# A change to a kernel

A Trainium2 kernel in raw Bass. Each change is traced through the code before it is run; then its result is given, and at the end why.

## The inputs

From the reference program:

~~~python
kernel_name = 'mk_gnn_preln_d4_gnn_r32_1f10a5'
~~~

The reference program's inputs, by name, type and shape:

~~~text
x: float32 [3125, 32]
src: int32 [53125]
dst: int32 [53125]
edge_attr_16: float32 [53125, 16]
edge_type_20: int32 [53125]
L0_gnn_V1: float32 [8, 32, 32]
L0_gnn_a1: float32 [20, 8]
L0_gnn_loop1: float32 [32, 32]
L0_gnn_b1: float32 [32]
L0_gnn_V2: float32 [8, 32, 32]
L0_gnn_a2: float32 [20, 8]
L0_gnn_loop2: float32 [32, 32]
L0_gnn_b2: float32 [32]
L2_gnn_W1f: float32 [80, 64]
L2_gnn_b1f: float32 [64]
L2_gnn_W2f: float32 [64, 32]
L2_gnn_b2f: float32 [32]
L2_gnn_W1b: float32 [80, 64]
L2_gnn_b1b: float32 [64]
L2_gnn_W2b: float32 [64, 32]
L2_gnn_b2b: float32 [32]
L2_gnn_W1n: float32 [64, 64]
L2_gnn_b1n: float32 [64]
L2_gnn_W2n: float32 [64, 32]
L2_gnn_b2n: float32 [32]
L3_gnn_Wq: float32 [32, 32]
L3_gnn_Wk: float32 [32, 32]
L3_gnn_Wv: float32 [32, 32]
L3_gnn_Wo: float32 [32, 32]
~~~

## The kernel

This version passes the check below. Parts that the changes do not touch are left out, as marked.

~~~python
from contextlib import ExitStack
import concourse.bass as bass
from concourse import mybir
ALU = mybir.AluOpType
ACT = mybir.ActivationFunctionType
F32 = mybir.dt.float32
BF16 = mybir.dt.bfloat16
F16 = mybir.dt.float16
I32 = mybir.dt.int32
U32 = mybir.dt.uint32
AX_X = mybir.AxisListType.X
P = 128
# ... lines 13 to 16 left out
F = 32
FE = 16
HID = 64
HEADS, DH = 4, 8
LN_EPS = 1e-5
NB = (N + P - 1) // P
NP_ = NB * P
# ... lines 24 to 26 left out
G = 8
BUFS = 5
T = ((E - NB) // P + NB + BUFS * G - 1) // (BUFS * G) * (BUFS * G)
ROUNDS = T // G // BUFS
ONE, DSTL, SRC, TYPE, REC = FE, FE + 1, FE + 2, FE + 3, FE + 4
SG = 5
SB = 5
# ... lines 34 to 37 left out
BANK = 512
class Steps:
    def __init__(self, eng, sem, base=0):
        self.eng, self.sem, self.base, self.count = eng, sem, base, 0
    def done(self, instruction):
        instruction.then_inc(self.sem, 1)
        self.count += 1
        self.eng.wait_ge(self.sem, self.base + self.count)
# ... lines 46 to 59 left out
def top(x):
    v = x.bitcast(BF16)
    dims = " ".join(f"d{i}" for i in range(1, len(x.shape) - 1))
    v = v.rearrange(f"p {dims} (x two) -> p {dims} x two", two=2)
    return v[(slice(None),) * (len(x.shape)) + (1,)]
def split_parts(dve, v, x):
    v.done(dve.tensor_tensor(x[:, 1], x[:, 0], top(x[:, 0]), ALU.subtract))
    return dve.tensor_tensor(x[:, 2], x[:, 1], top(x[:, 1]), ALU.subtract)
def build(nc, a, out):
    ctx = ExitStack()
    def sb(stack, name, shape, dt=F32):
        return stack.enter_context(nc.sbuf_tensor(name, shape, dt))
    def ps(stack, name, shape, dt=F32):
        return stack.enter_context(nc.psum_tensor(name, shape, dt))
    taken = []
    def sem(stack, name):
        taken.append(stack.enter_context(nc.semaphore(name)))
        return taken[-1]
    def clear_semaphores():
# ... lines 79 to 85 stand in the diff
                        pool.sem_clear(range(first, n + 1))
                        first = following
        taken.clear()
    with ctx:
        d = {
# ... lines 91 to 96 stand in the diff
            "ident": sb(ctx, "ident", [P, P]),
            "identb": sb(ctx, "identb", [P, P], BF16),
            "iota": sb(ctx, "iota", [P, P]),
            "iotab": sb(ctx, "iota_bf16", [P, P], BF16),
            "ones": sb(ctx, "ones", [P, P]),
            "x": sb(ctx, "x_nodes", [P, NB * F]),
            "h": sb(ctx, "h_nodes", [P, NB * F]),
            "xc": sb(ctx, "x_centred", [P, NB * F]),
            "sq": sb(ctx, "x_squared", [P, NB * F]),
            "stat": sb(ctx, "ln_stats", [P, 4, NB]),
            "hT": sb(ctx, "h_transposed", [F + 1, NP_]),
            "dstl": sb(ctx, "dst_in_block", [P, T]),
            "dcol": sb(ctx, "dst_columns", [1, 2, T], I32),
            "last_tile": sb(ctx, "last_tiles", [1, NB], I32),
# ... lines 111 to 116 stand in the diff
                s["idx_msg"] = sb(first, "message_indices", [P, T], U32)
                sort_edges(nc, a, s, d, sb, ps, sem)
                relational_layers(nc, a, s, d, sb, ps, sem)
# ... lines 120 to 126 stand in the diff
def nodes_in(sp, tile, dram, signal):
    sp.dma_start(tile[:, 0:(NB - 1) * F].rearrange("p (b f) -> p b f", f=F),
                 dram[0:(NB - 1) * P, :].rearrange("(b p) f -> p b f", p=P)).then_inc(signal, 16)
    sp.dma_start(tile[0:LAST, (NB - 1) * F:NB * F], dram[(NB - 1) * P:N, :]).then_inc(signal, 16)
def sort_edges(nc, a, s, d, sb, ps, sem):
    with ExitStack() as st:
        stage = sb(st, "stage", [EP, EC, REC])
        dst = sb(st, "dst_in", [EP, EC], I32)
        src = sb(st, "src_in", [EP, EC], I32)
        typ = sb(st, "type_in", [EP, EC], I32)
        row = sb(st, "sorted_row", [EP, EC], U32)
        counts_ready = sem(st, "counts_ready")
        with ExitStack() as st2:
# ... lines 140 to 168 left out
            with nc.Block() as block:
                @block.sync
                def _(sp):
                    sp.dma_start(dst[:], a["dst"].rearrange("(p c) -> p c", p=EP)).then_inc(loaded, 16)
                    sp.dma_start(src[:], a["src"].rearrange("(p c) -> p c", p=EP)).then_inc(staged, 16)
                    sp.dma_start(typ[:], a["edge_type_20"].rearrange("(p c) -> p c", p=EP)).then_inc(staged, 16)
                    sp.dma_start(stage[:, :, 0:FE], a["edge_attr_16"].rearrange("(p c) f -> p c f", p=EP))\
                        .then_inc(staged, 16)
                    sp.wait_ge(recs, 2)
                    sp.dma_start(d["sorted"].rearrange("(p t) w -> p (t w)", p=P),
                                 s["rec"][:].rearrange("p t w -> p (t w)")).then_inc(pads, 16)
                    sp.wait_ge(staged, 48)
                    sp.wait_ge(pads, 16)
                @block.gpsimd
                def _(pool):
                    pool.memset(s["ident"][:], 0.0).then_inc(consts, 1)
# ... lines 185 to 187 left out
                    pool.iota(s["iota"][:], pattern=[[1, P]], base=0, channel_multiplier=0,
                              allow_small_or_imprecise_dtypes=True).then_inc(consts, 1)
                    pool.iota(s["iotab"][:], pattern=[[1, P]], base=0, channel_multiplier=0,
                              allow_small_or_imprecise_dtypes=True).then_inc(consts, 1)
                    pool.iota(tno[:], pattern=[[1, T]], base=0, channel_multiplier=0,
                              allow_small_or_imprecise_dtypes=True).then_inc(consts, 1)
                    pool.wait_ge(consts, 7)
                    for m in (s["ident"], s["identb"]):
                        pool.affine_select(out=m[:], in_=m[:], compare_op=ALU.not_equal, fill=1.0, base=0,
                                           pattern=[[-1, P]], channel_multiplier=1).then_inc(consts, 1)
                    pool.affine_select(out=below[:], in_=below[:], compare_op=ALU.is_ge, fill=1.0, base=0,
                                       pattern=[[-1, P]], channel_multiplier=1).then_inc(consts, 1)
# ... lines 200 to 203 left out
                def _(act):
                    act.wait_ge(staged, 48)
                    act.copy(stage[:, :, SRC], src[:])
                    act.copy(stage[:, :, TYPE], typ[:])
                @block.vector
                def _(dve):
# ... lines 210 to 254 left out
                    v.done(dve.tensor_scalar(dblk[:], pdb[0:1, 0:T], float(NB - 1), None, ALU.min))
                    dve.tensor_scalar(s["any_tile"][:], tiles[0:1, :], 1.0, None, ALU.min)
                    v.done(dve.tensor_scalar(tot[0:1, :], upto[0:1, :], -1.0, 0.0, ALU.add, ALU.max))
                    dve.tensor_scalar(s["last_tile"][:], tot[0:1, :], float(OW), None, ALU.mult)
                    dve.tensor_scalar(s["dcol"][:, 0, :], dblk[:], float(F), None, ALU.mult)
                    dve.tensor_scalar(s["dcol"][:, 1, :], dblk[:], 1.0, None, ALU.mult)
                @block.tensor
                def _(pe):
                    pe.wait_ge(consts, 10)
                    pe.wait_ge(counts_ready, 1)
                    pe.matmul(pcnt[:, 0:NB], s["ones"][0:EP, :], cnt[:], start=True, stop=True)
                    pe.matmul(pcnt[:, NB:2 * NB], below[0:EP, :], cnt[:], start=False, stop=True,
                              skip_group_check=True).then_inc(counts_ready, 1)
                    pe.wait_ge(cols, 1)
                    pe.matmul(pcol[0:NB, 0:1], upto[0:1, :], s["ones"][0:1, 0:1], start=True, stop=True)\
                        .then_inc(cols, 1)
                    pe.wait_ge(tmap, 1)
                    pe.matmul(pdb[0:1, 0:T], s["ones"][0:NB, 0:1], past[:], start=True, stop=True)\
                        .then_inc(tmap, 1)
        with ExitStack() as st2:
            sbuf = [sb(st2, f"scatter_rows{g}", [EP, SG, REC]) for g in range(SB)]
            ibuf = [sb(st2, f"scatter_index{g}", [EP, SG], U32) for g in range(SB)]
            sent = [sem(st2, f"scattered{g}") for g in range(SB)]
            rows_ready = sem(st2, "rows_ready")
            index_ready = sem(st2, "index_ready")
            go = sem(st2, "scatter_waits")
            W, load_weights, make_weights, w_ready = relation_weights(a, sb, sem, st2, 1)
            front = table_stage(nc, a, s, d, sb, ps, sem, st2, 1, W, w_ready)
            with nc.Block() as block:
                @block.gpsimd
                def _(pool):
                    make_weights(pool)
                    with pool.Fori(0, EC // (SG * SB)) as it:
                        for g in range(SB):
                            pool.wait_ge(rows_ready, it * SB + g + 1)
                            pool.sem_inc(go, 1)
                            pool.wait_ge(index_ready, it * SB + g + 1)
                            pool.sem_inc(go, 1)
                            for c in range(SG):
                                pool.indirect_dma_start(
                                    out=d["sorted"], out_offset=bass.IndirectOffsetOnAxis(ap=ibuf[g][:, c:c + 1], axis=0),
                                    in_=sbuf[g][:, c, :], in_offset=None).then_inc(sent[g], 16)
                    for g in range(SB):
                        pool.wait_ge(sent[g], 16 * SG * (EC // (SG * SB)))
                @block.scalar
                def _(act):
                    def copies(i, first):
                        for g in range(SB):
                            if not first:
                                act.wait_ge(sent[g], i * (16 * SG))
                            act.copy(sbuf[g][:], stage[:, bass.ds((i * SB + g) * SG, SG), :]).then_inc(rows_ready, 1)
                    copies(0, True)
                    front["act"](act)
                    with act.Fori(1, EC // (SG * SB)) as it:
                        copies(it, False)
                @block.vector
                def _(dve):
                    def copies(i, first):
                        for g in range(SB):
                            if not first:
                                dve.wait_ge(sent[g], i * (16 * SG))
                            dve.tensor_copy(ibuf[g][:], row[:, bass.ds((i * SB + g) * SG, SG)]).then_inc(index_ready, 1)
                    copies(0, True)
                    front["dve"](dve)
                    with dve.Fori(1, EC // (SG * SB)) as it:
                        copies(it, False)
                @block.tensor
                def _(pe):
                    front["pe"](pe)
                @block.sync
                def _(sp):
                    load_weights(sp)
                    front["sp"](sp)
    with ExitStack() as st:
        f = sb(st, "index_scratch", [P, T])
        back = sem(st, "records_back")
        vs = sem(st, "index_steps")
        with nc.Block() as block:
            @block.sync
            def _(sp):
                sp.dma_start(s["rec"][:].rearrange("p t w -> p (t w)"),
                             d["sorted"].rearrange("(p t) w -> p (t w)", p=P)).then_inc(back, 16)
            @block.vector
            def _(dve):
                v = Steps(dve, vs)
                dve.wait_ge(back, 16)
                v.done(dve.tensor_copy(s["dstl"][:], s["rec"][:, :, DSTL]))
                v.done(dve.tensor_copy(s["idx_src"][:], s["rec"][:, :, SRC]))
                v.done(dve.tensor_scalar(f[:], s["rec"][:, :, SRC], float(R), None, ALU.mult))
                v.done(dve.tensor_tensor(s["idx_msg"][:], f[:], s["rec"][:, :, TYPE], ALU.add))
# ... lines 345 to 356 left out
    v.done(dve.scalar_tensor_tensor(out=h3, in0=c3, scalar=0.0, in1=bc(3), op0=ALU.max, op1=ALU.mult))
# ... lines 358 to 375 left out
def relation_weights(a, sb, sem, st, layer):
# ... lines 377 to 381 left out
    def load(sp):
        sp.dma_start(V[:], a[f"L0_gnn_V{layer}"].rearrange("b i o -> i b o")).then_inc(w_in, 16)
        sp.dma_start(coef[:], a[f"L0_gnn_a{layer}"].rearrange("(z r) b -> z (r b)", z=1)
                     .to_broadcast([F, R * NBASIS])).then_inc(w_in, 16)
    def make(eng):
# ... lines 387 to 396 left out
        eng.sem_inc(w_ready, 1)
    return W, load, make, w_ready
def table_stage(nc, a, s, d, sb, ps, sem, st, layer, W, w_ready):
    half = R * F // 2
    y = [sb(st, f"message_rows{layer}{i}", [P, R * F]) for i in range(2)]
    pt = [ps(st, f"p_turn{layer}{i}", [P, BANK]) for i in range(2)]
    py = [[ps(st, f"p_message{layer}{i}{j}", [P, BANK]) for j in range(2)] for i in range(2)]
    x_in, x_zeroed = (sem(st, f"{n}{layer}") for n in ("x_in", "x_zeroed"))
    h_ready, vs, ln_var, ln_std = (sem(st, f"{n}{layer}") for n in ("h_ready", "vsteps", "ln_var", "ln_std"))
    turned, taken, made = (sem(st, f"{n}{layer}") for n in ("turned", "taken", "messages_made"))
# ... lines 407 to 419 left out
    def dve_part(dve):
# ... lines 421 to 426 left out
        dve.sem_inc(h_ready, 1)
# ... lines 428 to 433 left out
    def act_part(act):
        if layer == 1:
            norm_scalar(act, s, ln_var, ln_std)
        for b in range(NB):
# ... lines 438 to 440 left out
            act.copy(y[b % 2][:, half:2 * half], py[b % 2][1][:, 0:half]).then_inc(got[1], 1)
    def pe_part(pe):
        transpose_nodes(pe, s, pt, h_ready, turned, taken)
        pe.wait_ge(taken, TURNS)
# ... lines 445 to 451 left out
                last = pe.matmul(py[b % 2][j][:, 0:half], s["hT"][0:F, b * P:(b + 1) * P],
                                 w2[:, j * half:(j + 1) * half], start=True, stop=True)
            last.then_inc(made, 1)
    return {"sp": sp_part, "dve": dve_part, "act": act_part, "pe": pe_part}
def add_up_pass(nc, s, sb, ps, sem, name, table, index, init, finish):
    with ExitStack() as st:
        rows = [sb(st, f"{name}_rows{b}", [P, G, F]) for b in range(BUFS)]
# ... lines 459 to 465 stand in the diff
            @block.gpsimd
            def _(pool):
                if "pool" in parts:
                    parts["pool"](pool)
                with pool.Fori(0, ROUNDS) as i:
                    for b in range(BUFS):
                        pool.wait_ge(indexed, i * BUFS + b + 1)
                        pool.sem_inc(go, 1)
                        for t in range(G):
                            pool.indirect_dma_start(
                                out=rows[b][:, t, :], out_offset=None, in_=table,
                                in_offset=bass.IndirectOffsetOnAxis(ap=ibuf[b][:, t:t + 1], axis=0))\
                                .then_inc(gathered[b], 16)
            @block.vector
            def _(dve):
                with dve.Fori(0, ROUNDS) as i:
                    for b in range(BUFS):
                        g = i * BUFS + b
                        dve.wait_ge(used, g + 1)
                        dve.tensor_copy(ibuf[b][:], index[:, bass.ds(g * G, G)]).then_inc(indexed, 1)
                        for t in range(G):
                            last = dve.tensor_scalar(hot[b][:, t, :], s["iota"][:],
                                                     s["dstl"][:, bass.ds(g * G + t, 1)], None, ALU.is_equal)
                        last.then_inc(hot_ready, 1)
                if "dve" in parts:
                    parts["dve"](dve)
            @block.tensor
            def _(pe):
                pe.sem_inc(used, BUFS)
                parts["pe"](pe)
                regs = [pe.alloc_register(f"{name}_col{t}") for t in range(G)]
                with pe.Fori(0, ROUNDS) as i:
                    for b in range(BUFS):
                        g = i * BUFS + b
                        pe.load(regs, s["dcol"][0:1, 0, bass.ds(g * G, G)])
                        pe.wait_ge(hot_ready, g + 1)
                        pe.wait_ge(gathered[b], i * (16 * G) + 16 * G)
                        for t in range(G):
                            col = pe.snap(regs[t], min_val=0, max_val=(NB - 1) * F)
                            last = pe.matmul(acc[:, bass.ds(col, F)], hot[b][:, t, :], rows[b][:, t, :],
                                             start=False, stop=True, skip_group_check=True)
                        last.then_inc(used, 1)
# ... lines 508 to 510 left out
def clear_acc(pe, s, zeros, banks):
    for bank in banks:
        pe.matmul(bank, s["ones"][0:1, :], zeros[0:1, :], start=True, stop=True, skip_group_check=True)
def relational_layers(nc, a, s, d, sb, ps, sem):
    def layer(k, after, load=None, **more):
        with ExitStack() as st0:
            loop = sb(st0, f"w_loop{k}", [F + 1, F])
            loop_in = sem(st0, f"loop_in{k}")
            def init(st, acc):
# ... lines 520 to 525 left out
                def pe_part(pe):
                    pe.wait_ge(loop_in, 32)
                    for b in range(NB):
                        pe.matmul(acc[:, b * F:(b + 1) * F], s["hT"][:, b * P:(b + 1) * P], loop[:],
                                  start=(b * F % BANK == 0), stop=True, skip_group_check=True)
                return {"sp": sp_part, "pe": pe_part, **more}
            add_up_pass(nc, s, sb, ps, sem, f"rel{k}", d["messages"], s["idx_msg"], init, after)
# ... lines 533 to 537 left out
                def _(dve):
                    dve.tensor_scalar(s["h"][:], acc[:, 0:NB * F], 0.0, None, ALU.max)\
                        .then_inc(relu_done, 1)
                    dve.wait_ge(relu_done, 1)
                    front["dve"](dve)
# ... lines 543 to 545 left out
    with ExitStack() as st:
        relu_done = sem(st, "relu_done")
        W, load_weights, make_weights, w_ready = relation_weights(a, sb, sem, st, 2)
        layer(1, after_first, load=load_weights, dve=make_weights)
    layer(2, lambda st, acc: residual_norm(nc, s, d, sb, ps, sem, "a", acc))
def residual_norm(nc, s, d, sb, ps, sem, tag, acc):
    with ExitStack() as st:
        vs, ln_var, ln_std, h_ready, h_out = (sem(st, f"{n}_{tag}") for n in
                                              ("res_steps", "ln_var", "ln_std", "h_ready", "h_out"))
        with nc.Block() as block:
            @block.vector
            def _(dve):
                v = Steps(dve, vs)
                v.done(dve.tensor_tensor(s["x"][:], acc[:, 0:NB * F], s["x"][:], ALU.add))
                norm_vector(dve, s, v, ln_var, ln_std)
                dve.sem_inc(h_ready, 1)
            @block.scalar
            def _(act):
                norm_scalar(act, s, ln_var, ln_std)
            @block.sync
            def _(sp):
                sp.wait_ge(h_ready, 1)
# ... lines 568 to 588 stand in the diff
def flow_front(nc, a, s, sb, sem, st):
    f = {
        "W1": sb(st, "flow_w1", [XW, 2 * HID]),
        "W2": sb(st, "flow_w2", [2 * HID, 2 * F]),
        "b2": sb(st, "flow_b2", [P, 2 * F]),
        "Wn1": sb(st, "node_w1", [2 * F, HID]),
        "bn1": sb(st, "node_b1", [HID, 1]),
        "Wn2": sb(st, "node_w2", [HID + 1, F]),
        "total": sb(st, "flow_total", [P, NB, 2 * F]),
        "zeros": sb(st, "flow_zeros", [1, BANK]),
        "iotaj": sb(st, "iota_j", [P, QJ], F16),
# ... lines 600 to 605 left out
    w_in, w_zero, steps, const = (sem(st, f"flow_{n}") for n in ("weights_in", "w2_zeroed", "front_steps", "iota_made"))
    def sp_part(sp):
        W1, W2, b2 = f["W1"], f["W2"], f["b2"]
        w1f, w1b = a["L2_gnn_W1f"], a["L2_gnn_W1b"]
        for rows, frm, bwd in ((0, F, 0), (F, 0, F)):
            sp.dma_start(W1[rows:rows + F, 0:HID], w1f[frm:frm + F, :]).then_inc(w_in, 16)
            sp.dma_start(W1[rows:rows + F, HID:2 * HID], w1b[bwd:bwd + F, :]).then_inc(w_in, 16)
# ... lines 613 to 616 left out
        sp.dma_start(b2[:, 0:F], to_row(a["L2_gnn_b2f"]).to_broadcast([P, F])).then_inc(w_in, 16)
        sp.dma_start(b2[:, F:2 * F], to_row(a["L2_gnn_b2b"]).to_broadcast([P, F])).then_inc(w_in, 16)
# ... lines 619 to 631 left out
        v.done(dve.tensor_copy(si[:], s["rec"][:, :, SRC]))
# ... lines 633 to 643 left out
    def pool_part(pool):
        pool.iota(f["iotaj"][:], pattern=[[1, QJ]], base=0, channel_multiplier=0,
                  allow_small_or_imprecise_dtypes=True).then_inc(const, 1)
    return f, {"sp": sp_part, "dve": dve_part, "pool": pool_part}
def flow_layer(nc, a, s, d, sb, ps, sem, front):
    G = 4
    rounds = T // G // BUFS
    stage = stages(rounds)
    with ExitStack() as st:
        W1, W2, b2, Wn1, bn1, Wn2, total, zeros, iotaj, srcj, qm = (
            front[n] for n in ("W1", "W2", "b2", "Wn1", "bn1", "Wn2", "total", "zeros", "iotaj", "srcj", "qm"))
        back = sb(st, "backward_sums", [P, QJ])
        accF = ps(st, "flow_acc_fwd", [P, 2 * BANK])
        accB = ps(st, "flow_acc_bwd", [P, 2 * BANK])
        with ExitStack() as st2:
            ibuf = [sb(st2, f"flow_index{b}", [P, G], U32) for b in range(BUFS)]
            hot = [sb(st2, f"flow_onehot{b}", [P, G, P], BF16) for b in range(BUFS)]
            X = [sb(st2, f"flow_x{b}", [P, G, XW]) for b in range(BUFS)]
            OT = sb(st2, "flow_onehot_turned", [P, G, P], BF16)
            hpart = sb(st2, "flow_h_parts", [P, 3, NB * F])
# ... lines 664 to 667 left out
            J = [sb(st2, f"flow_onehot_j{b}", [P, G, QJ], BF16) for b in range(BUFS)]
            pOT = ps(st2, "p_onehot_turned", [P, 2 * BANK], BF16)
            pXT = ps(st2, "p_x_turned", [P, BANK])
            pH = ps(st2, "p_hidden", [P, BANK])
            pQ = ps(st2, "p_dst_rows", [P, BANK])
            (h_parts, vs, indexed, hot_ready, used, go, ot_done, ot_copied, q_done, q_copied, ea_copied, xt_done,
             xt_copied, h_done, hid_ready, m_done, ms, msg_ready, m_taken) = (
                sem(st2, f"flow_{n}") for n in
# ... lines 676 to 682 stand in the diff
                    with pool.Fori(0, rounds) as i:
                        for b in range(BUFS):
                            pool.wait_ge(indexed, i * BUFS + b + 1)
                            pool.sem_inc(go, 1)
                            for t in range(G):
                                pool.indirect_dma_start(
                                    out=X[b][:, t, 0:F], out_offset=None, in_=d["nodes"],
                                    in_offset=bass.IndirectOffsetOnAxis(ap=ibuf[b][:, t:t + 1], axis=0))\
                                    .then_inc(gathered[b], 16)
                @block.vector
                def _(dve):
                    v = Steps(dve, vs)
                    v.done(dve.tensor_copy(hpart[:, 0], s["h"][:]))
                    split_parts(dve, v, hpart[:]).then_inc(h_parts, 1)
                    MS = 3
                    def indices_and_onehots(i, g, b):
                        dve.wait_ge(used, g + 1)
                        dve.tensor_copy(ibuf[b][:], s["idx_src"][:, bass.ds(g * G, G)]).then_inc(indexed, 1)
                        for t in range(G):
                            last = dve.tensor_scalar(hot[b][:, t, :], s["iotab"][:],
                                                     s["dstl"][:, bass.ds(g * G + t, 1)], None, ALU.is_equal)
                        last.then_inc(hot_ready, 1)
                    def source_onehot(g, b, t):
                        dve.tensor_scalar(J[b][:, t, :], iotaj[:], srcj[:, bass.ds(g * G + t, 1)], None, ALU.is_equal)
                    def messages(i, g, b):
                        dve.wait_ge(m_done, g + 1)
                        dve.tensor_tensor(M[b][:, 0], pH[:, 0:2 * G * F].rearrange("p (t f) -> p t f", f=2 * F),
                                          b2[:].unsqueeze(1).to_broadcast([P, G, 2 * F]), ALU.add).then_inc(m_taken, 1)
# ... lines 711 to 715 left out
                        dve.tensor_tensor(M[b][:, 1], M[b][:, 0], top(M[b][:, 0]), ALU.subtract).then_inc(ms, 1)
                        source_onehot(g, b, 2)
                        dve.wait_ge(ms, g * MS + 2)
                        dve.tensor_tensor(M[b][:, 2], M[b][:, 1], top(M[b][:, 1]), ALU.subtract).then_inc(ms, 1)
# ... lines 720 to 733 left out
                def _(act):
                    def edges(i, g, b):
                        act.wait_ge(xt_done, g + 1)
                        act.copy(X[b][:, :, 2 * F:XW], s["rec"][:, bass.ds(g * G, G), 0:FE + 1]).then_inc(ea_copied, 1)
                    def onehots(i, g, b):
                        act.wait_ge(ot_done, g + 1)
                        act.copy(OT[:].rearrange("p t e -> p (t e)"), pOT[:, 0:G * P]).then_inc(ot_copied, 1)
# ... lines 741 to 747 left out
                    def inputs(i, g, b):
                        act.wait_ge(xt_done, g + 1 + BUFS)
                        act.copy(XT[:], pXT[0:XW, :]).then_inc(xt_copied, 1)
# ... lines 751 to 758 left out
                def _(pe):
                    regs = [[pe.alloc_register(f"flow_col{b}{t}") for t in range(G)] for b in range(BUFS)]
                    def col(b, t):
# ... lines 762 to 829 left out
                sem(st2, f"node_{n}") for n in ("steps", "back_ready", "back_turned", "back_taken", "turned", "taken",
                                                "hidden_done", "hidden_ready", "out_done", "ln_var", "ln_std",
                                                "x_ready", "h_out"))
# ... lines 833 to 855 left out
                def _(act):
                    for c in range(TURNS):
                        n = min(4, NB - 4 * c) * P
                        act.wait_ge(h_done, c + 1)
                        act.activation(HT[0:HID, 4 * P * c:4 * P * c + n], po[0:HID, (c % 2) * BANK:(c % 2) * BANK + n],
                                       ACT.Relu, bias=bn1[:, 0:1]).then_inc(h_ready, 1)
                    norm_scalar(act, s, ln_var, ln_std)
                @block.gpsimd
                def _(pool):
                    pool.memset(HT[HID:HID + 1, :], 1.0).then_inc(x_ready, 1)
# ... lines 866 to 897 left out
def attention_layer(nc, a, s, d, out, sb, ps, sem):
    with ExitStack() as st:
# ... lines 900 to 906 left out
        with ExitStack() as st2:
# ... lines 908 to 910 left out
            pt = [ps(st2, f"p_att_turn{i}", [P, BANK]) for i in range(2)]
            pp = [ps(st2, f"p_att_qkv{i}", [P, BANK]) for i in range(2)]
            turned, taken, q_done, q_taken, kv_out, kv_taken, h_ready, pre = (
                sem(st2, f"att_{n}") for n in
                ("turned", "taken", "qkv_done", "q_taken", "kv_out", "kv_taken", "h_ready", "prepared"))
            with nc.Block() as block:
                @block.gpsimd
                def _(pool):
                    pool.memset(pick[:], 0.0).then_inc(pre, 1)
                    for k in range(3):
                        pool.wait_ge(pre, k + 1)
                        pool.affine_select(out=pick[:], in_=pick[:], compare_op=ALU.not_equal, fill=1.0,
                                           base=-k * G * HEADS, pattern=[[-1, G * HEADS], [0, P]],
                                           channel_multiplier=1).then_inc(pre, 1)
                    pool.memset(negb[:], NEG)
                @block.sync
                def _(sp):
                    for i, n in enumerate(("Wq", "Wk", "Wv")):
                        sp.dma_start(Wp[:, i * F:(i + 1) * F], a[f"L3_gnn_{n}"]).then_inc(w_in, 16)
                    sp.dma_start(Wo[:], a["L3_gnn_Wo"]).then_inc(w_in, 16)
                    sp.wait_ge(kv_taken, TURNS)
                    sp.dma_start(d["kv"].rearrange("(b p) f -> p b f", p=P),
                                 kv[:].rearrange("p (b f) -> p b f", f=2 * F)).then_inc(kv_out, 16)
                    sp.wait_ge(kv_out, 16)
                @block.vector
                def _(dve):
                    dve.sem_inc(h_ready, 1)
                    copy_transposed(dve, dve.tensor_copy, s, pt, turned, taken)
                    for c in range(TURNS):
# ... lines 940 to 944 left out
                        dve.tensor_scalar(q[:, 0, 4 * F * c:4 * F * c + F * n].rearrange("p (b f) -> p b f", b=n),
                                          pp[c % 2][:, 0:3 * F * n].rearrange("p (b f) -> p b f", b=n)[:, :, 0:F],
                                          float(DH) ** -0.5, None, ALU.mult).then_inc(q_taken, 1)
# ... lines 948 to 951 left out
                def _(pe):
                    transpose_nodes(pe, s, pt, h_ready, turned, taken)
                    pe.wait_ge(taken, TURNS)
# ... lines 955 to 963 left out
        with ExitStack() as st2:
            PR = 4
            ibuf = [sb(st2, f"att_index{b}", [P, G], U32) for b in range(BUFS)]
            hot = [sb(st2, f"att_onehot{b}", [P, G, P], BF16) for b in range(BUFS)]
# ... lines 968 to 976 left out
            pOT = ps(st2, "p_att_onehot", [P, 2 * BANK], BF16)
            pQ = ps(st2, "p_att_rows", [P, BANK])
            pP = ps(st2, "p_att_parts", [P, 2 * BANK], BF16)
            pR = [ps(st2, f"p_att_scores{t}", [P, BANK]) for t in range(PR)]
            pO = ps(st2, "p_att_sums", [P, BANK])
            (indexed, hot_ready, go, ot_done, ot_copied, q_done, vs, parts_ready, parts_turned, parts_copied,
             score_done, max_ready, rows_done, gap_ready, e_ready, msg_ready, o_done, o_copied, max_kept, go_pe,
             tparts_ready, mparts_ready, ts, mst) = (
                sem(st2, f"attp_{n}") for n in
                ("indexed", "hot_ready", "waits", "ot_done", "ot_copied", "q_done", "steps", "parts_ready",
# ... lines 987 to 993 stand in the diff
                def _(pool):
                    with pool.Fori(0, ROUNDS) as i:
                        for b in range(BUFS):
                            pool.wait_ge(indexed, i * BUFS + b + 1)
                            pool.sem_inc(go, 1)
                            for t in range(G):
                                pool.indirect_dma_start(
                                    out=KV[b][:, t, :], out_offset=None, in_=d["kv"],
                                    in_offset=bass.IndirectOffsetOnAxis(ap=ibuf[b][:, t:t + 1], axis=0))\
                                    .then_inc(gathered[b], 16)
                @block.vector
                def _(dve):
                    VS = 3
                    def indices(i, g, b):
                        dve.tensor_copy(ibuf[b][:], s["idx_src"][:, bass.ds(g * G, G)]).then_inc(indexed, 1)
                    def onehots(i, g, b):
                        dve.wait_ge(o_done, g + 1)
                        for t in range(G):
                            last = dve.tensor_scalar(hot[b][:, t, :], s["iotab"][:],
                                                     s["dstl"][:, bass.ds(g * G + t, 1)], None, ALU.is_equal)
                        last.then_inc(hot_ready, 1)
                    def scores(i, g, b):
                        v = Steps(dve, vs, g * VS)
                        dve.wait_ge(gathered[b], i * (16 * G) + 16 * G)
# ... lines 1018 to 1022 left out
                        split_parts(dve, v, sc[b][:]).then_inc(parts_ready, 1)
# ... lines 1024 to 1031 left out
                    def maxima_parts(i, g, b):
                        dve.wait_ge(max_ready, g * G + G + PR)
                        split_parts(dve, Steps(dve, ts, g), tm[b][:]).then_inc(tparts_ready, 1)
# ... lines 1035 to 1038 left out
                    def messages(i, g, b):
# ... lines 1040 to 1045 left out
                        split_parts(dve, v, msg[b][:]).then_inc(mparts_ready, 1)
# ... lines 1047 to 1057 left out
                def _(act):
                    def masks(i, g, b):
                        act.wait_ge(ot_done, g + 1)
                        flat = lambda x: x[:].rearrange("p t e -> p (t e)")
                        act.copy(flat(OT[b]), pOT[:]).then_inc(ot_copied, 1)
                        act.activation(flat(away[b]), pOT[:], ACT.Identity, scale=-NEG, bias=negb[:, 0:1])\
                            .then_inc(ot_copied, 1)
                    def parts(i, g, b):
# ... lines 1066 to 1086 left out
                def _(pe):
                    regs = [pe.alloc_register(f"att_col{t}") for t in range(G)]
# ... lines 1089 to 1169 left out
                sem(st2, f"join_{n}") for n in ("steps", "edges_ready", "replicated", "gap_ready", "exp_ready",
                                                "att_ready", "turned", "taken", "out_done",
                                                "x_ready", "x_out"))
# ... lines 1173 to 1178 left out
                    v.done(dve.tensor_copy(dblk[:, 0:T], s["dcol"][:, 1, :]))
# ... lines 1180 to 1226 left out
                def _(act):
                    act.wait_ge(gap, 1)
                    act.activation(w[:], w[:], ACT.Exp).then_inc(wexp, 1)
# ... lines 1230 to 1250 left out
                def _(sp):
                    sp.wait_ge(x_ready, 1)
                    sp.dma_start(out[0:(NB - 1) * P, :].rearrange("(b p) f -> p b f", p=P),
                                 s["x"][:, 0:(NB - 1) * F].rearrange("p (b f) -> p b f", f=F)).then_inc(x_out, 16)
                    sp.dma_start(out[(NB - 1) * P:N, :], s["x"][0:LAST, (NB - 1) * F:NB * F]).then_inc(x_out, 16)
                    sp.wait_ge(x_out, 32)
# ... lines 1257 to 1274 left out
~~~

## The check

Each version is built for the chip and then run in the instruction-level simulator with its race detector on. The run must end, and the outputs must be finite and agree with the reference within bounds. A version can fail by a data race, a semaphore race, a deadlock, NaN or inf, wrong values, a read of memory that it has not written, or a refusal by the build. The simulator fills memory that was never written with NaN and refuses most reads of bytes that still belong to an earlier tile.

## Change 1, to the kernel above

~~~diff
--- before.py
+++ after.py
@@ -79,7 +79,7 @@
         with nc.Block() as block:
             @block.gpsimd
             def _(pool):
-                numbers = sorted(x.num for x in taken)
+                numbers = sorted(x.num for x in taken + s["gathered"][0] + s["gathered"][1])
                 first = numbers[0]
                 for n, following in zip(numbers, numbers[1:] + [None]):
                     if following != n + 1:
@@ -91,6 +91,7 @@
             "sorted": nc.dram_tensor("sorted_edges", (T * P, REC), F32, kind="Internal").ap(),
             "messages": nc.dram_tensor("message_table", (NP_ * R, F), F32, kind="Internal").ap(),
             "nodes": nc.dram_tensor("node_table", (NP_, F), F32, kind="Internal").ap(),
+            "src_rows": nc.dram_tensor("source_rows", (T, P), F16, kind="Internal").ap(),
             "kv": nc.dram_tensor("kv_table", (NP_, 2 * F), F32, kind="Internal").ap(),
         }
         s = {
@@ -111,6 +112,7 @@
             "any_tile": sb(ctx, "any_tiles", [1, NB]),
             "idx_src": sb(ctx, "src_indices", [P, T], U32),
         }
+        s["gathered"] = [[ctx.enter_context(nc.semaphore(f"gathered{k}{b}")) for b in range(BUFS)] for k in range(2)]
         with ExitStack() as with_records:
             s["rec"] = sb(with_records, "records", [P, T, REC])
             with ExitStack() as first:
@@ -120,7 +122,7 @@
             clear_semaphores()
             with ExitStack() as st:
                 front, parts = flow_front(nc, a, s, sb, sem, st)
-                sum_layer(nc, a, s, d, sb, ps, sem, **parts)
+                sum_layer(nc, a, s, d, sb, ps, sem, parts)
                 flow_layer(nc, a, s, d, sb, ps, sem, front)
         clear_semaphores()
         attention_layer(nc, a, s, d, out, sb, ps, sem)
@@ -459,7 +461,7 @@
         ibuf = [sb(st, f"{name}_index{b}", [P, G], U32) for b in range(BUFS)]
         hot = [sb(st, f"{name}_onehot{b}", [P, G, P]) for b in range(BUFS)]
         acc = ps(st, f"{name}_acc", [P, 2 * BANK])
-        gathered = [sem(st, f"{name}_gathered{b}") for b in range(BUFS)]
+        gathered = s["gathered"][0 if name == "rel1" else 1]
         indexed, hot_ready, used, go = (sem(st, f"{name}_{n}") for n in ("indexed", "onehot_ready", "used", "waits"))
         parts = init(st, acc)
         with nc.Block() as block:
@@ -568,21 +570,154 @@
                 sp.dma_start(d["nodes"].rearrange("(b p) f -> p b f", p=P),
                              s["h"][:].rearrange("p (b f) -> p b f", f=F)).then_inc(h_out, 16)
                 sp.wait_ge(h_out, 16)
-def sum_layer(nc, a, s, d, sb, ps, sem, **more):
-    with ExitStack() as st0:
-        zeros = sb(st0, "sum_zeros", [1, BANK])
-        zeroed = sem(st0, "sum_zeroed")
-        def init(st, acc):
-            def pe_part(pe):
-                pe.wait_ge(zeroed, 1)
-                clear_acc(pe, s, zeros, [acc[:, 0:BANK], acc[:, BANK:2 * BANK]])
-            return {"pe": pe_part, **more}
-        with nc.Block() as block:
-            @block.vector
-            def _(dve):
-                dve.memset(zeros[:], 0.0).then_inc(zeroed, 1)
-        add_up_pass(nc, s, sb, ps, sem, "sum", d["nodes"], s["idx_src"], init,
-                    lambda st, acc: residual_norm(nc, s, d, sb, ps, sem, "b", acc))
+def sum_layer(nc, a, s, d, sb, ps, sem, more):
+    G, PT, bufs = 11, 4, 4
+    rounds = T // G // bufs
+    assert rounds * bufs * G == T
+    GT = G - PT
+    MIDDLE = NP_ // 2
+    chunks = (T + P - 1) // P
+    with ExitStack() as st:
+        zeros = sb(st, "sum_zeros", [1, BANK])
+        srcf = sb(st, "sum_source", [P, T])
+        rows16 = sb(st, "sum_source_rows", [P, chunks, P], F16)
+        hpart = sb(st, "sum_h_parts", [P, 3, NB * F])
+        node = sb(st, "sum_node_numbers", [P, NB])
+        zeroed, numbered, vs, src_turned, src_taken, src_out = (
+            sem(st, f"sum_{n}") for n in ("zeroed", "numbered", "steps", "src_turned", "src_taken", "src_out"))
+        with ExitStack() as st2:
+            pt = ps(st2, "p_sum_source", [P, BANK])
+            with nc.Block() as block:
+                @block.gpsimd
+                def _(pool):
+                    pool.iota(node[:], pattern=[[P, NB]], base=-MIDDLE, channel_multiplier=1,
+                              allow_small_or_imprecise_dtypes=True).then_inc(numbered, 1)
+                @block.vector
+                def _(dve):
+                    v = Steps(dve, vs)
+                    v.done(dve.tensor_scalar(srcf[:], s["rec"][:, :, SRC], float(-MIDDLE), None, ALU.add))
+                    dve.memset(zeros[:], 0.0).then_inc(zeroed, 1)
+                    v.done(dve.tensor_copy(hpart[:, 0], s["h"][:]))
+                    v.done(split_parts(dve, v, hpart[:]))
+                    dve.wait_ge(src_turned, 1)
+                    for c in range(chunks):
+                        n = min(P, T - c * P)
+                        last = dve.tensor_copy(rows16[0:n, c, :], pt[0:n, c * P:(c + 1) * P])
+                    last.then_inc(src_taken, 1)
+                @block.tensor
+                def _(pe):
+                    pe.wait_ge(vs, 1)
+                    for c in range(chunks):
+                        n = min(P, T - c * P)
+                        last = pe.transpose(pt[0:n, c * P:(c + 1) * P], srcf[:, c * P:c * P + n], s["ident"][:])
+                    last.then_inc(src_turned, 1)
+                @block.sync
+                def _(sp):
+                    sp.wait_ge(src_taken, 1)
+                    full = T // P
+                    sp.dma_start(d["src_rows"][0:full * P, :].rearrange("(c p) e -> p c e", p=P),
+                                 rows16[:, 0:full, :]).then_inc(src_out, 16)
+                    sp.dma_start(d["src_rows"][full * P:T, :], rows16[0:T - full * P, full, :]).then_inc(src_out, 16)
+                    sp.wait_ge(src_out, 32)
+        with ExitStack() as st2:
+            rows = [sb(st2, f"sum_rows{b}", [P, GT, F]) for b in range(bufs)]
+            ibuf = [sb(st2, f"sum_index{b}", [P, GT], U32) for b in range(bufs)]
+            hot = [sb(st2, f"sum_onehot{b}", [P, GT, P]) for b in range(bufs)]
+            hotb = [sb(st2, f"sum_onehot_bf16_{b}", [P, PT, P], BF16) for b in range(bufs)]
+            srcs = [sb(st2, f"sum_sources{b}", [P, PT * P], F16) for b in range(bufs)]
+            which = [sb(st2, f"sum_source_onehot{b}", [P, NB, PT * P], BF16) for b in range(2)]
+            picked = [sb(st2, f"sum_picked{b}", [P, PT * 3 * F], BF16) for b in range(2)]
+            acc = ps(st2, "sum_acc", [P, 2 * BANK])
+            pp = [ps(st2, f"p_sum_picked{b}", [P, BANK]) for b in range(2)]
+            gathered = s["gathered"][0]
+            src_in = [sem(st2, f"sum_sources_in{b}") for b in range(bufs)]
+            indexed, hot_ready, which_ready, used, go, pick_done, pick_taken, src_used = (
+                sem(st2, f"sum_{n}") for n in ("indexed", "onehot_ready", "source_onehot_ready", "used", "waits",
+                                               "pick_done", "pick_taken", "sources_used"))
+            with nc.Block() as block:
+                @block.gpsimd
+                def _(pool):
+                    more["pool"](pool)
+                    with pool.Fori(0, rounds) as i:
+                        for b in range(bufs):
+                            pool.wait_ge(indexed, i * bufs + b + 1)
+                            pool.sem_inc(go, 1)
+                            for t in range(GT):
+                                pool.indirect_dma_start(
+                                    out=rows[b][:, t, :], out_offset=None, in_=d["nodes"],
+                                    in_offset=bass.IndirectOffsetOnAxis(ap=ibuf[b][:, t:t + 1], axis=0))\
+                                    .then_inc(gathered[b], 16)
+                @block.sync
+                def _(sp):
+                    with sp.Fori(0, rounds) as i:
+                        for b in range(bufs):
+                            sp.wait_ge(src_used, i * bufs + b + 1)
+                            sp.dma_start(srcs[b][:], d["src_rows"].rearrange("(z t) e -> z (t e)", z=1)
+                                         [:, bass.ds((i * bufs + b) * (G * P) + GT * P, PT * P)]
+                                         .to_broadcast([P, PT * P])).then_inc(src_in[b], 16)
+                    more["sp"](sp)
+                @block.vector
+                def _(dve):
+                    dve.sem_inc(src_used, bufs)
+                    with dve.Fori(0, rounds) as i:
+                        for b in range(bufs):
+                            g = i * bufs + b
+                            dve.wait_ge(used, g + 1)
+                            dve.tensor_copy(ibuf[b][:], s["idx_src"][:, bass.ds(g * G, GT)]).then_inc(indexed, 1)
+                            for t in range(G):
+                                here = hot[b][:, t, :] if t < GT else hotb[b][:, t - GT, :]
+                                iota = s["iota"] if t < GT else s["iotab"]
+                                last = dve.tensor_scalar(here, iota[:], s["dstl"][:, bass.ds(g * G + t, 1)], None,
+                                                         ALU.is_equal)
+                            last.then_inc(hot_ready, 1)
+                            dve.wait_ge(src_in[b], i * 16 + 16)
+                            dve.wait_ge(pick_done, g + 1)
+                            for c in range(NB):
+                                last = dve.tensor_scalar(which[b % 2][:, c, :], srcs[b][:], node[:, c:c + 1], None,
+                                                         ALU.is_equal)
+                            last.then_inc(which_ready, 1)
+                            dve.wait_ge(which_ready, g + 1)
+                            dve.sem_inc(src_used, 1)
+                    more["dve"](dve)
+                @block.scalar
+                def _(act):
+                    with act.Fori(0, rounds) as i:
+                        for b in range(bufs):
+                            act.wait_ge(pick_done, i * bufs + b + 1 + 2)
+                            act.copy(picked[b % 2][:], pp[b % 2][:, 0:PT * 3 * F]).then_inc(pick_taken, 1)
+                @block.tensor
+                def _(pe):
+                    pe.sem_inc(used, bufs)
+                    pe.sem_inc(pick_done, 2)
+                    pe.wait_ge(zeroed, 1)
+                    clear_acc(pe, s, zeros, [acc[:, 0:BANK], acc[:, BANK:2 * BANK]])
+                    regs = [pe.alloc_register(f"sum_col{t}") for t in range(G)]
+                    with pe.Fori(0, rounds) as i:
+                        for b in range(bufs):
+                            g = i * bufs + b
+                            pe.load(regs, s["dcol"][0:1, 0, bass.ds(g * G, G)])
+                            pe.wait_ge(which_ready, g + 1)
+                            for t in range(PT):
+                                for c in range(NB):
+                                    last = pe.matmul(pp[b % 2][:, t * 3 * F:(t + 1) * 3 * F],
+                                                     which[b % 2][:, c, t * P:(t + 1) * P],
+                                                     top(hpart[:])[:, :, c * F:(c + 1) * F],
+                                                     start=(c == 0), stop=(c == NB - 1))
+                            last.then_inc(pick_done, 1)
+                            pe.wait_ge(gathered[b], i * (16 * GT) + 16 * GT)
+                            for t in range(GT):
+                                col = pe.snap(regs[t], min_val=0, max_val=(NB - 1) * F)
+                                pe.matmul(acc[:, bass.ds(col, F)], hot[b][:, t, :], rows[b][:, t, :],
+                                          start=False, stop=True, skip_group_check=True)
+                            pe.wait_ge(pick_taken, g + 1)
+                            for t in range(PT):
+                                col = pe.snap(regs[GT + t], min_val=0, max_val=(NB - 1) * F)
+                                for k in range(3):
+                                    last = pe.matmul(acc[:, bass.ds(col, F)], hotb[b][:, t, :],
+                                                     picked[b % 2][:, (3 * t + k) * F:(3 * t + k + 1) * F],
+                                                     start=False, stop=True, skip_group_check=True)
+                            last.then_inc(used, 1)
+            residual_norm(nc, s, d, sb, ps, sem, "b", acc)
 def to_row(ap):
     return ap.rearrange("(z f) -> z f", z=1)
 XW = 2 * F + FE + 1
@@ -676,7 +811,7 @@
                 ("h_parts", "steps", "indexed", "hot_ready", "used", "waits", "ot_done", "ot_copied", "q_done",
                  "q_copied", "ea_copied", "xt_done", "xt_copied", "h_done", "hid_ready", "m_done", "mstep",
                  "msg_ready", "m_taken"))
-            gathered = [sem(st2, f"flow_gathered{b}") for b in range(BUFS)]
+            gathered = s["gathered"][1]
             with nc.Block() as block:
                 @block.gpsimd
                 def _(pool):
@@ -987,7 +1122,7 @@
                  "parts_turned", "parts_copied", "score_done", "max_ready", "rows_done", "gap_ready", "e_ready",
                  "msg_ready", "o_done", "o_copied", "max_kept", "tensor_waits",
                  "max_parts", "message_parts", "max_steps", "message_steps"))
-            gathered = [sem(st2, f"att_gathered{b}") for b in range(BUFS)]
+            gathered = s["gathered"][0]
             stage = stages(ROUNDS)
             with nc.Block() as block:
                 @block.gpsimd
~~~

### Trace

1. Hunks in the diff's order.
- `clear_semaphores` adds `s["gathered"][0] + s["gathered"][1]` to the numbers cleared.
- DRAM `src_rows` (T, P) F16 is added.
- `s["gathered"]` holds two lists of `BUFS` semaphores.
- The `sum_layer` call passes `parts` positionally.
- `add_up_pass` takes set 0 for "rel1", else set 1.
- `sum_layer` is rewritten: 11 tiles a group, 7 gathered (`GT`) and 4 picked by matmul (`PT`), 4 buffers, new PSUM `pt`, `acc`, `pp`, semaphores `src_in`, `which_ready`, `pick_done`, `pick_taken`, `src_used`.
- Flow takes set 1, attention set 0.

2. Could a shared gather semaphore start a pass above zero? The order is rel1 (0), rel2 (1), clear, sum (0), flow (1), clear, attention (0). No set is used twice between clears. Increments of rel1 are all met by `pe.wait_ge(gathered[b], i * (16 * G) + 16 * G)` before its block ends, and in sum by `i * (16 * GT) + 16 * GT`. Each clear is in its own Block, after those blocks. `s` is a local of `build`, and `gathered` is filled before the first clear. No stale count remains.

3. Shapes. `T` is a multiple of 40, and `assert rounds * bufs * G == T` needs a multiple of 44. E and N are in left-out lines; 440 is the natural common value. Then `rounds` = 10, `chunks` = 4, `pt` uses 4*128 = 512 fp32, exactly one bank. The tail is 440-384 = 56 rows. G = 11 fits only such a T.

4. First block. `srcf` done gives vs 1; PE waits `vs` 1 and turns chunks c = 0, 1, 3: outputs [128,128], [128,128], [56,128]. Each transpose may clear the bank's written bits, and nothing accumulates there, so the data of earlier chunks stays. DVE waits `src_turned` 1, then copies only `0:n`. `src_taken` on the last copy lets SP store 3*128 rows and 56 rows, and SP waits 32. Rows 56 to 127 of chunk 3 of `rows16` are never written and never read. `v.done` orders the copy to `hpart[:, 0]` and both splits.

5. Who orders `node` (pool iota) with DVE? `numbered` has no wait. The reader is in the next Block. The passing kernel hands `s["dcol"]`, written without an increment, to `pe.load` in a later Block, and `residual_norm` reads `acc` on DVE without a wait on PE, so the Block boundary orders engines. The same boundary covers `hpart` for PE.

6. Precision of the compare. `acc` of 2 banks limits NB*F to 1024, so NP_ ≤ 4096 and source minus `MIDDLE` lies within ±2048, exact in F16. `node[p, c]` = 128c + p - MIDDLE in fp32. The three `top` parts of `h` sum to h to fp32 accuracy, and picked values pass through BF16 unchanged. An edge's row has one 1 over all c, so the pick is exact. Would a padded node row of NaN poison it through 0*NaN? `s["h"]` comes from `residual_norm` over all NB*F columns, and `x_zeroed` names a zeroing of x; its lines are left out. The passing flow layer splits the same whole `s["h"]`.

7. `srcs`. `src_used` starts at 4. SP at g = 0 needs 1; g = 4 needs 5, given after DVE passes `dve.wait_ge(which_ready, g + 1)` at g = 0, so reads of `srcs[0]` are complete. The last g = 39 reads offset 39*1408 + 896 = 55808, length 512, end 56320 = 440*128. Semaphore `src_in[b]` has one DMA in flight; targets are 16, 32, ..., 160, so a partial count cannot be borrowed.

8. `which[b % 2]`. `pick_done` starts at 2. DVE at g needs g+1: g = 0 and 1 pass; g = 2 needs 3, given after picks of g = 0, the last reader of slot 0. At g = 39 it needs 40, given by picks of 37. Four buffers keep b%2 = g%2.

9. `hot_ready` is no longer waited on: can PE read `hot` early? PE waits `which_ready` g+1, whose carrier follows the `hot` writes on DVE. The Trainium skill's PSUM page calls the ScalarE, VectorE and GpSimdE queues strict FIFO and says engine-attached updates fire on completion. The later DVE instruction's increment covers the earlier ones.

10. `pp` and `picked`. ACT at g waits `pick_done` g+3, meaning picks of g. PE writes `pp[b%2]` at g = 2 after it has waited `pick_taken` 2, covering the copies of 0 and 1. ACT writes `picked[0]` at g = 2 only after picks of 2, which follow the accumulations of 0; the TensorE page states that matmuls complete in program order. While ACT reads one `pp` bank, PE writes only `acc`, different banks.

11. Accumulation flags. In `pp`, `start=(c == 0)` for t = 1 clears the bank's bits after t = 0 has ended, so its data survives. `acc` is cleared over both banks, later adds use start=False. 4*96 = 384 columns fit a bank. The rhs `top(hpart[:])[:, :, ...]` is [P, 3, 32], 96 elements, against 96 output columns.

12. Gather side. `used` starts at 4; g = 4 needs 5, from the last matmul of g = 0, after all readers of `rows[0]`, `hot[0]`, `hotb[0]`. `ibuf[0]` was consumed because PE waited for `gathered`. Cycle test: DVE(g) needs PE(g-4), picks(g-2) and SP(g); SP(g) needs DVE(g-4); PE(g) needs DVE(g), the gathers and ACT(g). No cycle.

13. `more["sp"]` now runs after SP's loop, and `more["dve"]` after DVE's, as before on DVE. Neither loop waits for the parts, so no ring forms.

14. Space: if NB = 24, `which` takes 2*24*512*2 = 49152 bytes, the other new buffers about 42 KB, over a base near 90 KB. The exact sum needs unseen sizes. PSUM uses 4 banks. `pe.load` takes 11 registers instead of 8; the Trainium skill does not say a limit.

15. Weighing: no race, stale count or ring was found. The riskiest new access is PE's read of `hot`, closed by `pe.wait_ge(which_ready, g + 1)` and DVE's order. What remains is a build limit of space, registers or the assert. The forecast is a pass.

Verdict before the run: it passes the check (chance of passing: 80 in 100).

### Result

The version deadlocked.

~~~text
DeadlockException: Deadlock detected!
simulate(): machine quiescent with 18 timeline(s) still parked — deadlock:
  core 0 I-13831: parked on SemWait { wait: SyncWait { sync_type: semaphore, id: 199, ant_name: Some("sum_sources_used"), wait_mode: sem_ge_reg, wait_value: None, wait_reg: Some("SP_tmp_3392") }, receive_overhead_ns: 0 }
  core 0 I-13881: parked on SemWait { wait: SyncWait { sync_type: semaphore, id: 100, ant_name: Some("gathered00"), wait_mode: sem_ge_reg, wait_value: None, wait_reg: Some("PE_tmp_4066") }, receive_overhead_ns: 12 }
  core 0 I-3260: parked on Pool's wait for descriptor-ring space: semaphore 101 is at 448 and must reach 1856, the software DGE's count for a DMA issued earlier. If it was cleared without a dma_reset, or decremented other than by inc_swdge_sem(mode="sub"), Pool hangs here on hardware too.
  core 0 I-3857: parked on SemWait { wait: SyncWait { sync_type: semaphore, id: 197, ant_name: Some("sum_pick_done"), wait_mode: sem_ge_reg, wait_value: None, wait_reg: Some("DVE_tmp_3772") }, receive_overhead_ns: 7 }
[cut]
~~~

## Trying a fix

Pool is parked because semaphore 101 is at 448 and must reach 1856. The printed list is cut. Id 100 is `gathered00`, so 101 is likely `gathered01`. Sum adds 7 * 16 = 112 per round to a buffer: four rounds give 448. With `T` likely 440, rel1 had added 11 * 128 = 1408, and 1408 + 448 = 1856. `numbers = sorted(... + s["gathered"][0] + s["gathered"][1])` zeroes the value through `sem_clear`, but the software DGE keeps its count. Reusing set 0 in sum sets this off; PE, DVE and SP then starve. Flow on set 1 and attention on set 0 repeat it. Each pass needs its own uncleared set. Carrying bases onward would also need flow's left-out waits, and the signature of `dma_reset` is not printed.

~~~diff
--- before.py
+++ after.py
@@ -80,5 +80,5 @@
             @block.gpsimd
             def _(pool):
-                numbers = sorted(x.num for x in taken + s["gathered"][0] + s["gathered"][1])
+                numbers = sorted(x.num for x in taken)
                 first = numbers[0]
                 for n, following in zip(numbers, numbers[1:] + [None]):
@@ -113,5 +113,5 @@
             "idx_src": sb(ctx, "src_indices", [P, T], U32),
         }
-        s["gathered"] = [[ctx.enter_context(nc.semaphore(f"gathered{k}{b}")) for b in range(BUFS)] for k in range(2)]
+        s["gathered"] = [[ctx.enter_context(nc.semaphore(f"gathered{k}{b}")) for b in range(BUFS)] for k in range(5)]
         with ExitStack() as with_records:
             s["rec"] = sb(with_records, "records", [P, T, REC])
@@ -630,5 +630,5 @@
             acc = ps(st2, "sum_acc", [P, 2 * BANK])
             pp = [ps(st2, f"p_sum_picked{b}", [P, BANK]) for b in range(2)]
-            gathered = s["gathered"][0]
+            gathered = s["gathered"][2]
             src_in = [sem(st2, f"sum_sources_in{b}") for b in range(bufs)]
             indexed, hot_ready, which_ready, used, go, pick_done, pick_taken, src_used = (
@@ -812,5 +812,5 @@
                  "q_copied", "ea_copied", "xt_done", "xt_copied", "h_done", "hid_ready", "m_done", "mstep",
                  "msg_ready", "m_taken"))
-            gathered = s["gathered"][1]
+            gathered = s["gathered"][3]
             with nc.Block() as block:
                 @block.gpsimd
@@ -1123,5 +1123,5 @@
                  "msg_ready", "o_done", "o_copied", "max_kept", "tensor_waits",
                  "max_parts", "message_parts", "max_steps", "message_steps"))
-            gathered = s["gathered"][0]
+            gathered = s["gathered"][4]
             stage = stages(ROUNDS)
             with nc.Block() as block:
~~~

Each gathering pass now starts on semaphores whose value and software DGE count are both zero, and neither is changed afterwards except by its own DMAs. An older pass's final values also stay readable for any ring wait. The waits keep their targets. The patch holds 15 more semaphores for the whole kernel, which shifts the other numbers; 256 exist, and that should suffice. The remaining risk is a fault in the later part of sum, flow or attention that the deadlock hid. Chance of passing: 84 in 100.

The patched version stopped with an error in the simulator.

~~~text
RuntimeError: Attempt to update semaphore #139 attp_max_steps but it's being used by a software dma
~~~

### A second try, on top of the first

The ring deadlock is no longer reported, and a fault of number reuse now shows, brought out by the first patch's shift. `attp_max_steps`, a compute semaphore, received number 139, which a software DMA still holds. Freed numbers are handed out again. The gather sets stay in `ctx` and, if numbered on from 100, take 100 to 124. The other printed `indirect_dma_start` users are the five semaphores `sent = [sem(st2, f"scattered{g}") ...]`, taken after `counts_ready` and some left-out ones, so likely around 135 to 139. Their stack closes, `sem_clear` zeroes only their values, and attention wraps round to them. Holding 15 more numbers moved that meeting onto this name. The scatter semaphores must therefore also stay taken for the whole kernel and out of `taken`, as the gather sets do; shifting numbers again would only hide the reuse.

~~~diff
--- before.py
+++ after.py
@@ -114,4 +114,5 @@
         }
         s["gathered"] = [[ctx.enter_context(nc.semaphore(f"gathered{k}{b}")) for b in range(BUFS)] for k in range(5)]
+        s["scattered"] = [ctx.enter_context(nc.semaphore(f"scattered{g}")) for g in range(SB)]
         with ExitStack() as with_records:
             s["rec"] = sb(with_records, "records", [P, T, REC])
@@ -277,5 +278,5 @@
             sbuf = [sb(st2, f"scatter_rows{g}", [EP, SG, REC]) for g in range(SB)]
             ibuf = [sb(st2, f"scatter_index{g}", [EP, SG], U32) for g in range(SB)]
-            sent = [sem(st2, f"scattered{g}") for g in range(SB)]
+            sent = s["scattered"]
             rows_ready = sem(st2, "rows_ready")
             index_ready = sem(st2, "index_ready")
~~~

All printed software DMAs now signal numbers that no other use can receive, and each starts from zero in its only pass. Numbers reused by attention likely come from the first stretch, which was cleared. Thirty numbers are held throughout, five more than before. The risks are a software DMA in a left-out line, a reused number not yet cleared, and a later fault in attention. The error appeared at an attention semaphore, so it does not show that the sums are right. Chance of passing: 82 in 100.

The patched version passed the check.

The patched version passes in the simulator and was not run on a chip. The patch cures the clear-and-reuse and keeps the picking by matmul, but gives up sharing two sets and holds 30 numbers. That number 139 was a scatter semaphore is a guess at left-out lines; the pass fits it, but numbers moved again. The second try says that the first patch's shift of numbers brought this fault out. No run shows that: change 1's own run stopped in sum, before attention, so the same kind of clash may already have been in it. "Each pass needs its own uncleared set" is too strong: the message also allows a `dma_reset` with the clear. No run tested the flow, attention or clear hunk alone.

## Why change 1 failed

The rule comes from the first message: for a semaphore that software DMAs raise, the software DGE keeps a count of its own, and a clear without a `dma_reset` leaves that count standing. Pool then waits for ring space on a target that no issued gather can supply. The message says that Pool "hangs here on hardware too".

Before the change each pass took its gather semaphores afresh, as in `gathered = [sem(st, f"{name}_gathered{b}") for b in range(BUFS)]`, so no line gathered again on a semaphore by design after its clear. Whether a number came round again rested on the allocator.

The second message gives a second rule: a number in use by a software DMA may not be updated as an ordinary semaphore. Closing the stack that took it does not end that use. If number 139 was a scatter semaphore, as guessed, the `sem_clear` calls did not end it either.

The trace in hindsight. Step 2 went wrong. It asked only whether a semaphore value starts above zero, and ended "No stale count remains". It treated the clear as harmless, although Pool also waits on these semaphores for ring space.

The printed code showed the pattern: `s["gathered"][0]` raised by Pool's DMAs in rel1, cleared by `pool.sem_clear(range(first, n + 1))` with no DMA reset in sight, then raised by Pool's DMAs again in sum.

Step 12's "No cycle" covered DVE, PE, SP and ACT, but took Pool's gathers as always issuable and left out the ring-space wait. Step 15 repeated that omission. No step asked which numbers later semaphores would receive, which is what stopped the first try.

Step 4 listed the transposed chunks as "c = 0, 1, 3" with three outputs; with `chunks` = 4 the loop turns c = 0, 1, 2 and 3, three of [128,128] and one of [56,128]. That slip has no part in the deadlock. Step 14's NB = 24 was a guess; the printed `NB = (N + P - 1) // P`, with 3125 rows of x, gives 25. The arithmetic of steps 7 and 8 recounts correctly, and the patched version keeps those synchronisation lines.

To carry over. When a change clears a semaphore that Pool-issued DMAs increment and later reuses it for more of them, check the software DGE's running count as well as the semaphore value, and look for a `dma_reset` beside the clear. Check too whether another semaphore can receive its number while the software DMA's use of that number still stands.
